# A change to a kernel

A Trainium2 kernel in raw Bass. Each change is traced through the code before it is run; then its result is given, and at the end why.

## The inputs

From the reference program:

~~~python
kernel_name = 'mk_vit_tower_d1_tok_img1024_r4_81ce07'
~~~

The reference program's inputs, by name, type and shape:

~~~text
x: float32 [8, 64, 64, 64]
L0_tok_w1: float32 [256, 1024]
L0_tok_b1: float32 [1024]
L0_tok_w2: float32 [1024, 256]
L0_tok_b2: float32 [256]
L0_tok_gamma: float32 [256]
L0_tok_beta: float32 [256]
L0_attn_in_proj_w: float32 [1288, 256]
L0_attn_conv_w: float32 [768, 1, 4]
L0_attn_conv_b: float32 [768]
L0_attn_norm_w: float32 [512]
L0_attn_out_proj_w: float32 [256, 512]
L0_attn_dt_bias: float32 [8]
L0_attn_A_log: float32 [8]
L0_attn_D_param: float32 [8]
L0_ffn_ln_gamma: float32 [256]
L0_ffn_ln_beta: float32 [256]
L0_ffn_fc1_q: int32 [256, 1024]
L0_ffn_fc1_scales: float32 [2, 1024]
L0_ffn_fc1_bias: float32 [1024]
L0_ffn_fc2_q: int32 [1024, 256]
L0_ffn_fc2_scales: float32 [8, 256]
L0_ffn_fc2_bias: float32 [256]
~~~

## The kernel

This version passes the check below. Parts that the changes do not touch are left out, as marked.

~~~python
from contextlib import ExitStack
import concourse.bass as bass
from concourse import mybir
ALU = mybir.AluOpType
ACT = mybir.ActivationFunctionType
F32 = mybir.dt.float32
F32R = mybir.dt.float32r
I32 = mybir.dt.int32
P = 128
EPS = 1e-5
class Count:
    def __init__(self, loop, per, extra):
# ... lines 13 to 30 left out
def at(value):
    return value.loop.register(value) if isinstance(value, Count) else value
def vit_tower(nc, x, tok_w1, tok_b1, tok_w2, tok_b2, tok_gamma, tok_beta, in_proj_w, conv_w, conv_b,
# ... lines 34 to 38 left out
    HID = tok_w1.shape[1]
    DM = tok_w2.shape[1]
    NH = dt_bias.shape[0]
    DI = out_proj_w.shape[1]
    HD = DI // NH
    NS = (conv_w.shape[0] - DI) // 2
    TAPS = conv_w.shape[2]
    HALO = TAPS - 1
    E_ALL = in_proj_w.shape[0]
    T = 2 * P
# ... lines 49 to 51 left out
    NT = HID // P
    KM = DM // P
    KI = DI // P
    NCV = conv_w.shape[0] // P
    RING = 4
    assert CIN * 4 == 2 * P and KM == 2 and NS == P and PER_B == 4 and fc1_q.shape[1] == HID
    ctx = ExitStack()
    with ctx:
        def sb(name, shape, dt=F32):
            return ctx.enter_context(nc.sbuf_tensor(name, shape, dt))
        def sem(name):
            return ctx.enter_context(nc.semaphore(name))
        w1 = [sb(f"w1_{p}", [P, KM, HID], F32R) for p in ("hi", "lo")]
        w2 = [sb(f"w2_{p}", [P, NT, DM], F32R) for p in ("hi", "lo")]
        win = [sb(f"win_{p}", [P, KM, E_ALL], F32R) for p in ("hi", "lo")]
        wout = [sb(f"wout_{p}", [P, KI, DM], F32R) for p in ("hi", "lo")]
        f1 = [sb(f"f1_{p}", [P, KM, HID], F32R) for p in ("hi", "lo")]
        f2 = [sb(f"f2_{p}", [P, NT, DM], F32R) for p in ("hi", "lo")]
        ident = sb("ident", [P, P])
# ... lines 71 to 73 left out
        b1c = sb("b1c", [P, NT])
        fcb = sb("fcb", [P, NT])
        fcb_raw = sb("fcb_raw", [P, NT])
        fcb_part = sb("fcb_part", [P, NT])
        cw = sb("cw", [P, NCV, TAPS])
        cb = sb("cb", [P, NCV])
        nw = sb("nw", [P, KI])
        lng = sb("lng", [P, KM])
        lnb = sb("lnb", [P, KM])
        gam = sb("gam", [P, DM])
        bet = sb("bet", [P, DM])
        b2r = sb("b2r", [P, DM])
        fb2 = sb("fb2", [P, DM])
        dpar = sb("dpar", [P, NH])
        dtb = sb("dtb", [P, 2, NH])
        alog = sb("alog", [P, 2, NH])
        expa = sb("expa", [P, 2, NH])
# ... lines 91 to 93 left out
        ffull = sb("ffull", [P, RING, T])
        hid = [sb(f"hid_{p}", [P, NT, T], F32R) for p in ("hi", "lo")]
        ytok = sb("ytok", [P, 2, DM])
        h1 = sb("h1", [P, 2, 2, DM])
        u = sb("u", [P, 2, DM])
        uT = [sb(f"uT_{p}", [P, KM, T], F32R) for p in ("hi", "lo")]
        raw = sb("raw", [P, NCV, HALO + T])
        acc = sb("acc", [P, 3, T])
        xc = sb("xc", [P, NCV, T])
        sz = sb("sz", [P, 2, DI])
# ... lines 104 to 117 left out
        dmat = sb("dmat", [P, NH, P])
        dlast = sb("dlast", [P, NH])
        S = sb("S", [P, DI])
        yb = sb("yb", [P, 2, DI])
# ... lines 122 to 127 left out
        res = sb("res", [P, 2, 2, DM])
        f = sb("f", [P, 2, DM])
        fT = [sb(f"fT_{p}", [P, KM, T], F32R) for p in ("hi", "lo")]
        ob = sb("ob", [P, 2, DM])
# ... lines 132 to 139 left out
        wide = [bank("wide0"), bank("wide1")]
        tmb = bank("tmb")
        trb = bank("trb")
        bcb = bank("bcb")
        yib = bank("yib")
        yxb = bank("yxb")
# ... lines 146 to 154 stand in the diff
        dequant = sem("dequant")
        w_turned = sem("w_turned")
        w_hi = sem("w_hi")
        w_lo = sem("w_lo")
        beta_product = sem("beta_product")
        fcb_ready = sem("fcb_ready")
# ... lines 161 to 260 left out
            return known(k, lambda i: i >= 1)
        def heads(ap):
# ... lines 263 to 276 stand in the diff
                return [[w[:, i, :] for w in w1]]
            if kind == "w2":
                return [[w[:, i * HALF:(i + 1) * HALF, :].rearrange("p k n -> p (k n)") for w in w2]]
            if kind == "win":
                e0, e1 = i * 4 * P, min((i + 1) * 4 * P, E_ALL)
                return [[w[:, k, e0:e1] for w in win] for k in range(KM)]
# ... lines 283 to 290 stand in the diff
            n_parts += len(parts(kind, i))
# ... lines 292 to 332 stand in the diff
        @block.sync
        def _(sp):
            def load_x(j, q):
                if not (isinstance(j, int) and j >= TILES):
                    wait(sp, xs_hi, j - 1)
                    wait(sp, xs_lo, j - 1)
                    if isinstance(j, int):
                        img = j // PER_B
                    else:
                        img = (j - q % PER_B) // PER_B
                    for a in range(2):
                        sp.dma_start(xin[q % 2][a * CIN:(a + 1) * CIN, :].rearrange("c (r w) -> c r w", w=WW),
                                     x_rows[a, img, q % PER_B]).then_inc(x_loaded[q % 2], 16)
# ... lines 346 to 351 stand in the diff
                    for a in range(2):
                        sp.dma_start(xin[q % 2][a * CIN:(a + 1) * CIN, :].rearrange("c (r w) -> c r w", w=WW),
                                     x_rows[a, bass.ds(k.loop.image + 2, 1), q][0]).then_inc(x_loaded[q % 2], 16)
                if has_prev(k):
                    for c in range(2):
                        g = 2 * (k - 1) + c
# ... lines 358 to 371 stand in the diff
                elif kind == "w2":
                    sp.dma_start(dst.rearrange("p (k n) -> p k n", n=DM),
                                 tok_w2[i * HALF * P:(i + 1) * HALF * P, :].rearrange("(k p) n -> p k n", p=P)).then_inc(s, 16)
                elif kind == "win":
                    rows = min(4 * P, E_ALL - i * 4 * P)
                    full = rows // P
                    sp.dma_start(dst[:, 0:full * DM].rearrange("p (k n) -> p k n", n=DM),
# ... lines 379 to 404 stand in the diff
        @block.gpsimd
        def _(pool):
            pool.memset(ident[:, :], 0.0).then_inc(ident_ready, 1)
            pool.memset(ident4[:, :, :], 0.0).then_inc(ident_ready, 1)
            pool.memset(notfirst[:, :], 1.0).then_inc(ident_ready, 1)
            pool.memset(zeros[:, :], 0.0).then_inc(ident_ready, 1)
            pool.memset(S[:, :], 0.0).then_inc(ident_ready, 1)
            pool.memset(mhalf[:, :], -0.5).then_inc(ident_ready, 1)
            pool.wait_ge(ident_ready, 6)
            pool.affine_select(out=ident[:, :], in_=ident[:, :], compare_op=ALU.not_equal, fill=1.0, base=0,
                               pattern=[[-1, P]], channel_multiplier=1).then_inc(ident_ready, 1)
            pool.affine_select(out=ident4[:, :, :], in_=ident4[:, :, :], compare_op=ALU.not_equal, fill=1.0,
                               base=0, pattern=[[0, 4], [-1, P]], channel_multiplier=1).then_inc(ident_ready, 1)
# ... lines 418 to 469 left out
            def residual(k, q, c):
# ... lines 471 to 473 left out
                pool.tensor_tensor(res[:, par, c, :], h2[:, c, :], x3[:, c, :], ALU.add).then_inc(res_steps, 1)
                pool.wait_ge(res_steps, at(2 * g + 1))
                pool.tensor_tensor(res[:, par, c, :], res[:, par, c, :], fb2[:, :], ALU.add).then_inc(res_steps, 1)
            def halo(j, q):
                wait(pool, taps, 3 * NCV * j)
                passed(pool)
                if q % PER_B == 0:
                    pool.memset(raw[:, :, 0:HALO], 0.0).then_inc(halo_ready, 1)
                else:
# ... lines 483 to 488 stand in the diff
                    decay_x(k, 0)
                    add_skip(k, 0)
# ... lines 491 to 506 left out
                if has_scan(k):
                    decay_x(k, 1)
                    skip_x(k, 1)
                    std_x3(k, 0)
# ... lines 511 to 538 stand in the diff
                wait(act, tok1_done, NT * j)
                act.activation(xs[0][:, :, :], xin[q % 2][:, :].rearrange("p (t b) -> p b t", b=2),
                               ACT.Copy).then_inc(xs_hi, 1)
            def x_and_b(k, c):
# ... lines 543 to 548 left out
                act.activation(btm[:, :], yib[:, 0:NS], ACT.Copy).then_inc(btm_done, 1)
# ... lines 550 to 555 left out
            def square(k, c):
# ... lines 557 to 560 left out
                act.activation(sq[:, :], yb[:, c, :], ACT.Square, accum_out=ssum[:, c:c + 1]).then_inc(sq_done, 1)
            def hidden(i, func, bias, done, full, full_done, hi_done, lo_done, hid_free, between):
                for n in range(NT + 1):
                    if n < NT:
                        act.wait_ge(done, at(NT * i + n + 1))
                        wait(act, lo_done, NT * i + n + 1 - RING)
                        act.activation(full[:, n % RING, :], wide[n % 2][:, 0:T], func,
                                       bias=bias[:, n:n + 1]).then_inc(full_done, 1)
                    if n >= 1:
                        if n == 1:
                            wait(act, *hid_free)
                        act.wait_ge(full_done, at(NT * i + n))
                        act.activation(hid[0][:, n - 1, :], full[:, (n - 1) % RING, :], ACT.Copy).then_inc(hi_done, 1)
                    between(n)
# ... lines 575 to 584 stand in the diff
                else:
                    for n in range(NT):
# ... lines 587 to 590 left out
                if has_prev(k):
                    act.wait_ge(fT_done, at(i + 1))
                    wait(act, fc1_done, NT * i)
                    act.activation(fT[0][:, :, :], yxb[:, :].rearrange("p (k t) -> p k t", t=T),
# ... lines 595 to 602 stand in the diff
                if has_next(k):
# ... lines 604 to 611 left out
                if has_next(k):
                    act.wait_ge(halo_ready, at(j + 1))
                    for n in range(NCV):
                        m = NCV * j + n
                        act.wait_ge(xbc_done, at(m + 1))
                        act.activation(raw[:, n, HALO:HALO + T], wide[n % 2][:, 0:T], ACT.Copy).then_inc(raw_done, 1)
                        wait(act, xc_done, m - 2)
                        act.activation(acc[:, n % 3, :], wide[n % 2][:, 0:T], ACT.Identity,
# ... lines 620 to 624 left out
                    for c in range(2):
                        act.wait_ge(z_done, at(2 * j + c + 1))
                        wait(act, gated, 2 * j - 1 + c)
                        act.activation(sz[:, c, :], wide[c][:, :], ACT.Silu).then_inc(sz_done, 1)
# ... lines 629 to 634 stand in the diff
                    act.activation(dex[:, :, :], dab[:, :, :], ACT.Exp, scale=-1.0).then_inc(dt_act, 1)
# ... lines 636 to 639 left out
                    act.activation(dec[:, :, :], da[:, :, :], ACT.Exp, scale=-1.0).then_inc(dt_act, 1)
                    act.preload_act_table_set("gelu_and_others")
            def conv_silu(k, j, n):
# ... lines 643 to 646 left out
                    wait(act, yinter_done, 2 * j)
# ... lines 648 to 653 stand in the diff
        def _(pe):
            def product(dst, pairs):
                n = len(pairs)
                for m, (lhs, rhs) in enumerate(pairs):
                    pe.matmul(dst, lhs[0], rhs[0], start=(m == 0), stop=False)
# ... lines 659 to 691 stand in the diff
                if c == 1:
# ... lines 693 to 699 left out
                for n in range(KI):
                    last = pe.transpose(trb[:, n * P:(n + 1) * P], xc[:, n, t], ident[:, :])
                last.then_inc(xT_done, 1)
                wait(pe, yb_done, g)
                pe.transpose(yib[:, 0:NS], xc[:, KI, t], ident[:, :]).then_inc(bT_done, 1)
# ... lines 705 to 709 left out
            def spread(k, q, c, half):
                g, par = 2 * k + c, q % 2
                wait(pe, scan_done, 2 * g + half)
                for h in range(4):
                    col = decz[:, par, c, half * 4 + h:half * 4 + h + 1]
                    last = pe.transpose(bcb[:, h * P:(h + 1) * P], col.to_broadcast([P, P]), ident[:, :])
                last.then_inc(bcast_done, 1)
            def scan_products(k, c):
# ... lines 718 to 726 left out
                for h in range(NH):
                    if h % 4 == 0:
                        pe.wait_ge(mask_done, at(2 * g + h // 4 + 1))
                    last = pe.matmul(yib[:, h * HD:(h + 1) * HD], dmat[:, h, :], xdt[:, h * HD:(h + 1) * HD],
# ... lines 731 to 737 left out
            def turn_y(k, c):
                g = 2 * k + c
                pe.wait_ge(gated, at(g + 1))
                for n in range(KI):
                    last = pe.transpose(trb[:, n * P:(n + 1) * P], yb[:, c, n * P:(n + 1) * P], ident[:, :])
# ... lines 743 to 761 left out
            def tok2(j, c):
                for m in range(NT):
                    pe.wait_ge(tok_lo, at(NT * j + m + 1))
                    last = product_part(tmb[:, 0:DM], hid, w2, m, c)
                last.then_inc(tok2_done, 1)
            def fc2(i, c):
                for m in range(NT):
                    pe.wait_ge(fc_lo, at(NT * i + m + 1))
                    last = product_part(tmb[:, 0:DM], hid, f2, m, c)
                last.then_inc(fc2_done, 1)
            def product_part(dst, lhs, rhs, m, c):
                for o, (a, b) in enumerate(((0, 0), (0, 1), (1, 0))):
                    last = pe.matmul(dst, lhs[a][:, m, c * P:(c + 1) * P], rhs[b][:, m, :],
                                     start=(m == 0 and o == 0), stop=(m == NT - 1 and o == 2))
                return last
            def turn_pair(dst, src):
                for n in range(KM):
                    for c in range(2):
                        last = pe.transpose(dst[:, n * T + c * P:n * T + (c + 1) * P], src[:, c, n * P:(n + 1) * P],
# ... lines 781 to 792 left out
            def step(k, q):
# ... lines 794 to 796 left out
                for n in range(NT):
                    if has_next(k):
# ... lines 799 to 802 left out
                        product(wide[n % 2][:, 0:T], [([w[:, m, n * P:(n + 1) * P] for w in w1], [v[:, m, :] for v in xs])
                                                      for m in range(KM)]).then_inc(tok1_done, 1)
# ... lines 805 to 812 left out
                            turn_products(k)
# ... lines 814 to 823 stand in the diff
                if has_prev(k):
                    pe.wait_ge(ya_done, at(2 * k + 1) if has_scan(k) else 2 * TILES)
                    pe.wait_ge(f_done, at(2 * i + 2))
                    turn_pair(yxb, f).then_inc(fT_done, 1)
# ... lines 828 to 833 stand in the diff
                        pe.wait_ge(y_stats, at(10 * j + 6))
# ... lines 835 to 840 stand in the diff
                    if has_prev(k):
                        if n >= 2:
                            pe.wait_ge(silu_done, at(NT * i + n - 1))
                        elif has_next(k):
                            pe.wait_ge(gelu_done, at(NT * j + NT + n - 1))
                        elif has_scan(k):
                            pe.wait_ge(sz_done, 2 * k + n + 1)
                        else:
                            pe.wait_ge(silu_done, NT * i + n - 1)
                        product(wide[n % 2][:, 0:T], [([w[:, m, n * P:(n + 1) * P] for w in f1], [v[:, m, :] for v in fT])
# ... lines 851 to 856 stand in the diff
                    pe.wait_ge(u_done, at(2 * j + 2))
# ... lines 858 to 862 left out
                if has_prev(k):
                    if has_scan(k):
                        pe.wait_ge(h2_stats, at(8 * k + 1))
                    else:
# ... lines 867 to 872 stand in the diff
                    if has_next(k):
                        pe.wait_ge(uT_lo, at(j + 1))
                    else:
                        pe.wait_ge(xtm_done, 2 * k + 2)
# ... lines 877 to 882 stand in the diff
                                       [([v[:, m, c * P:(c + 1) * P] for v in uT], [w[:, m, E_ALL - NH:E_ALL] for w in win])
                                        for m in range(KM)])
                    last.then_inc(dt_done, 1)
# ... lines 886 to 893 left out
                if has_next(k):
                    for n in range(4, NCV):
                        channels(k, j, n)
                    for c in range(2):
                        pe.wait_ge(tap0_done, at(NCV * j + NCV + c - 1))
                        product(wide[c][:, :], [([v[:, m, c * P:(c + 1) * P] for v in uT], [w[:, m, 0:DI] for w in win])
                                                for m in range(KM)]).then_inc(z_done, 1)
                if has_prev(k):
                    if has_scan(k):
                        pe.wait_ge(h2_stats, at(8 * k + 5))
# ... lines 904 to 932 stand in the diff
                                  ALU.subtract).then_inc(lo_done, 1)
            def scan(k, c, half):
                g, hs = 2 * k + c, slice(4 * half, 4 * half + 4)
# ... lines 936 to 939 left out
                dve.tensor_tensor_scan(dmat[:, hs, :].rearrange("p h t -> p (h t)"), bcb[:, :],
                                       ident4[:, :, :].rearrange("p h t -> p (h t)"), 0.0,
                                       ALU.mult, ALU.add).then_inc(scan_done, 1)
            def keep_last(k, c, half):
                g, hs = 2 * k + c, slice(4 * half, 4 * half + 4)
# ... lines 945 to 1048 left out
            def step(k, q):
                j, i = k + 1, k - 1
                for n in range(NT):
# ... lines 1052 to 1055 left out
                    if has_scan(k):
# ... lines 1057 to 1067 left out
                            mask(k, 0, 1)
                        if n == 6:
# ... lines 1070 to 1075 stand in the diff
                    state(k, q, 0)
                if has_next(k):
# ... lines 1078 to 1083 stand in the diff
                if has_prev(k):
                    dve.wait_ge(fT_hi, at(i + 1))
                    dve.tensor_tensor(fT[1][:, :, :], yxb[:, :].rearrange("p (k t) -> p k t", t=T), fT[0][:, :, :],
                                      ALU.subtract).then_inc(fT_lo, 1)
                if has_next(k):
                    make_h1(j, q + 1, 0)
# ... lines 1090 to 1095 stand in the diff
                if has_next(k):
                    make_h1(j, q + 1, 1)
# ... lines 1098 to 1100 left out
                rows = []
                if has_next(k):
                    rows.append(rows_h1(j, q + 1, 1))
# ... lines 1104 to 1109 stand in the diff
                    if has_prev(k):
                        hidden_lo(i, n, ffull, fc_hi, fc_lo)
                    if has_next(k) and n in (1, 4):
                        norm_u(j, q + 1, n // 4)
                    if has_scan(k) and n == 2:
                        scan(k, 1, 1)
# ... lines 1116 to 1121 stand in the diff
                if has_scan(k):
                    own_part(k, 1)
# ... lines 1124 to 1157 left out
            def convolve(j, n):
                seq = 3 * (NCV * j + n)
                for t in range(1, TAPS):
                    for m in (n, n + 1):
# ... lines 1162 to 1167 left out
                        dve.scalar_tensor_tensor(out=acc[:, m % 3, :], in0=raw[:, m, o:o + T],
                                                 scalar=cw[:, m, HALO - t:HALO - t + 1], in1=acc[:, m % 3, :],
                                                 op0=ALU.mult, op1=ALU.add).then_inc(taps, 1)
            def step_bias(j):
                dve.wait_ge(dt_done, at(j + 1))
                dve.tensor_tensor(dtr[:, :, :], bcb[:, 0:2 * NH].rearrange("p (c h) -> p c h", c=2), dtb[:, :, :],
                                  ALU.add).then_inc(dt_vec, 1)
            def time_steps(j, q):
                par = q % 2
                dve.wait_ge(dt_vec, at(4 * j + 1))
# ... lines 1178 to 1183 stand in the diff
                dve.tensor_scalar(decz[:, par, :, :], dec[:, :, :], notfirst[:, 0:1], None,
                                  ALU.mult).then_inc(dt_vec, 1)
            def multiply_up(k):
                dve.wait_ge(decT_done, at(k + 1))
                dve.tensor_tensor_scan(pT[:, :], tmb[0:2 * NH, 0:P], zeros[0:2 * NH, :], 1.0, ALU.mult,
                                       ALU.add).then_inc(pT_done, 1)
            def keep_products(k, q):
                dve.wait_ge(ppT_done, at(k + 1))
                dve.tensor_copy(pp[:, q % 2, :, :, :].rearrange("p a c h -> p (a c h)"),
                                tmb[:, P:P + 4 * NH]).then_inc(pp_done, 1)
            steps(dve, step)
_INS = ['x', 'L0_tok_w1', 'L0_tok_b1', 'L0_tok_w2', 'L0_tok_b2', 'L0_tok_gamma', 'L0_tok_beta',
        'L0_attn_in_proj_w', 'L0_attn_conv_w', 'L0_attn_conv_b', 'L0_attn_norm_w', 'L0_attn_out_proj_w',
        'L0_attn_dt_bias', 'L0_attn_A_log', 'L0_attn_D_param', 'L0_ffn_ln_gamma', 'L0_ffn_ln_beta',
        'L0_ffn_fc1_q', 'L0_ffn_fc1_scales', 'L0_ffn_fc1_bias', 'L0_ffn_fc2_q', 'L0_ffn_fc2_scales',
        'L0_ffn_fc2_bias']
_OUTS = [((8, 1024, 256), 'float32')]
def kernel(**inputs):
# ... lines 1202 to 1207 left out
    for name in _INS:
        a = _np.ascontiguousarray(inputs[name])
        arrays[f"in_{name}_dram"] = a
        args.append(nc.dram_tensor(f"in_{name}_dram", a.shape, _mybir.dt.from_np(a.dtype), kind="ExternalInput").ap())
    for i, (shape, dtype) in enumerate(_OUTS):
        dt = _mybir.dt.from_np(_np.dtype(dtype))
        args.append(nc.dram_tensor(f"out_{i}_dram", shape, dt, kind="ExternalOutput").ap())
# ... lines 1215 to 1218 left out
~~~

## The check

Each version is built for the chip and then run in the instruction-level simulator with its race detector on. The run must end, and the outputs must be finite and agree with the reference within bounds. A version can fail by a data race, a semaphore race, a deadlock, NaN or inf, wrong values, a read of memory that it has not written, or a refusal by the build. The simulator fills memory that was never written with NaN and refuses most reads of bytes that still belong to an earlier tile. The race detector takes semaphore waits and drains, with what follows from them, as order. Queue order serves between TensorE's matmuls and transposes, except in the row-tile case below; on another engine it does not order a compute instruction's write after an earlier compute instruction's read, whatever the distance. It also counts as data races, when nothing orders them, two engines on one PSUM bank and 32-partition quadrant, reads included; two matmuls from different row tiles of one tiling mode into one bank and quadrant; and two Pool instructions in which different Q7 cores both read or both write the same 16 partitions, the cores being counted from each operand's start partition. A wait on an engine's compute instruction covers its earlier compute instructions. Most reads of SBUF or PSUM bytes last written under another tensor's name are refused, padding included.

## Change 1, to the kernel above

~~~diff
--- before.py
+++ after.py
@@ -146,9 +146,11 @@
         dsb = bank("dsb")
         waits_passed = sem("waits_passed")
         x_loaded = [sem("x_loaded0"), sem("x_loaded1")]
+        tok_const_loaded = sem("tok_const_loaded")
         const_loaded = sem("const_loaded")
-        w_loaded = [sem("w_loaded0"), sem("w_loaded1")]
-        scale_loaded = [sem("scale_loaded0"), sem("scale_loaded1")]
+        w_loaded = [sem(f"w_loaded{n}") for n in range(8)]
+        fc_loaded = [sem(f"fc_loaded{n}") for n in range(3)]
+        scale_loaded = [sem(f"scale_loaded{n}") for n in range(3)]
         ident_ready = sem("ident_ready")
         const_ready = sem("const_ready")
         expa_ready = sem("expa_ready")
@@ -263,14 +265,11 @@
             return ap.rearrange("p (h d) -> p h d", h=NH)
         def per_head(ap):
             return ap.unsqueeze(2).to_broadcast([P, NH, HD])
-        stage = [dmat[:, :, :].rearrange("p h t -> p (h t)"), yb[:, :, :].rearrange("p c n -> p (c n)")]
-        scale_stage = [h1[:, :, :, :].rearrange("p a c n -> p (a c n)"),
-                       res[:, :, :, :].rearrange("p a c n -> p (a c n)")]
         W1ROWS = tok_w1.rearrange("(c a b) n -> a c b n", a=2, b=2)
         LOADS = []
         LOADS += [("w1", k) for k in range(KM)] + [("w2", k) for k in range(2)]
         LOADS += [("win", k) for k in range(3)] + [("wout", 0)]
-        LOADS += [("f1", k) for k in range(KM)] + [("f2", k) for k in range(2)]
+        LOADS += [("f1", k) for k in range(4)] + [("f2", k) for k in range(4)]
         HALF = NT // 2
         def parts(kind, i):
             if kind == "w1":
@@ -283,8 +282,8 @@
             if kind == "wout":
                 return [[w[:, k, :] for w in wout] for k in range(KI)]
             if kind == "f1":
-                return [[w[:, i, :] for w in f1]]
-            return [[w[:, i * HALF:(i + 1) * HALF, :].rearrange("p k n -> p (k n)") for w in f2]]
+                return [[w[:, i // 2, (i % 2) * 4 * P:(i % 2 + 1) * 4 * P] for w in f1]]
+            return [[w[:, 2 * i:2 * i + 2, :].rearrange("p k n -> p (k n)") for w in f2]]
         FIRST_PART, n_parts = [], 0
         for kind, i in LOADS:
             FIRST_PART.append(n_parts)
@@ -292,41 +291,57 @@
         FIRST_PART.append(n_parts)
         IN_FC = [n for n, (kind, _) in enumerate(LOADS) if kind in ("f1", "f2")]
         TURNED = [n for n, (kind, _) in enumerate(LOADS) if kind in ("win", "wout")]
+        flat2, flat3 = "p a b -> p (a b)", "p a b c -> p (a b c)"
+        stage = [raw[:, :, :].rearrange(flat2)[:, 0:HID], h1[:, :, :, :].rearrange(flat3),
+                 ffull[:, :, :].rearrange(flat2), res[:, :, :, :].rearrange(flat3),
+                 dmat[:, :, :].rearrange(flat2), yb[:, :, :].rearrange(flat2),
+                 xc[:, 0:3, :].rearrange(flat2), sz[:, :, :].rearrange(flat2)]
+        FC_SLOTS = 3
+        for n in range(len(IN_FC)):
+            stage.append([stage[2][:, 0:2 * DM], stage[2][:, 2 * DM:4 * DM],
+                          f[:, :, :].rearrange(flat2)][n % FC_SLOTS])
+        scale_stage = [stage[3][:, 0:2 * DM], stage[3][:, 2 * DM:4 * DM], ob[:, :, :].rearrange(flat2)]
+        turn_banks = [[yxb, yib], [bcb, dsb]]
         def part_source(n, p):
             kind, i = LOADS[n]
-            if kind == "win":
-                width = min(4 * P, E_ALL - i * 4 * P)
-                return wide[p][:, 0:width]
-            if kind == "wout":
-                return wide[p % 2][:, (p // 2) * DM:(p // 2 + 1) * DM]
-            return stage[n % 2]
+            if n in TURNED:
+                banks = turn_banks[TURNED.index(n) % 2]
+                if kind == "win":
+                    return banks[p][:, 0:min(4 * P, E_ALL - i * 4 * P)]
+                return banks[p % 2][:, (p // 2) * DM:(p // 2 + 1) * DM]
+            return stage[n]
         def load_count(n):
-            return 16 * sum(2 if LOADS[m][0] == "w1" or LOADS[m] == ("win", 2) else 1 for m in range(n % 2, n + 1, 2))
+            if n in IN_FC:
+                o = IN_FC.index(n)
+                return fc_loaded[o % FC_SLOTS], 16 * (o // FC_SLOTS + 1)
+            return w_loaded[n], 32 if LOADS[n][0] == "w1" or LOADS[n] == ("win", 2) else 16
         def part_scale(n, p):
             kind, i = LOADS[n]
             if kind == "wout":
                 return nw[:, p:p + 1]
             if kind == "f1":
-                return lng[:, i:i + 1]
+                return lng[:, i // 2:i // 2 + 1]
             return 0.5 if kind == "f2" else 1.0
         block = ctx.enter_context(nc.Block())
+        TOK_CONSTS = [
+            (b1c[:, :], tok_b1.rearrange("(n p) -> p n", p=P)),
+            (b2r[:, :], tok_b2.partition_broadcast(P)),
+            (gam[:, :], tok_gamma.partition_broadcast(P)),
+            (bet[:, :], tok_beta.partition_broadcast(P)),
+        ]
         CONSTS = [
-            (b1c[:, :], tok_b1.rearrange("(n p) -> p n", p=P)),
-            (fcb_raw[:, :], fc1_bias.rearrange("(n p) -> p n", p=P)),
             (cw[:, :, :], conv_w.rearrange("(n p) o k -> p n (o k)", p=P)),
             (cb[:, :], conv_b.rearrange("(n p) -> p n", p=P)),
-            (nw[:, :], norm_w.rearrange("(n p) -> p n", p=P)),
-            (lng[:, :], ln_gamma.rearrange("(n p) -> p n", p=P)),
-            (lnb[:, :], ln_beta.rearrange("(n p) -> p n", p=P)),
-            (gam[:, :], tok_gamma.partition_broadcast(P)),
-            (bet[:, :], tok_beta.partition_broadcast(P)),
-            (b2r[:, :], tok_b2.partition_broadcast(P)),
-            (fb2[:, :], fc2_bias.partition_broadcast(P)),
-            (dpar[:, :], D_param.partition_broadcast(P)),
             (dtb[:, 0, :], dt_bias.partition_broadcast(P)),
             (dtb[:, 1, :], dt_bias.partition_broadcast(P)),
             (alog[:, 0, :], A_log.partition_broadcast(P)),
             (alog[:, 1, :], A_log.partition_broadcast(P)),
+            (nw[:, :], norm_w.rearrange("(n p) -> p n", p=P)),
+            (dpar[:, :], D_param.partition_broadcast(P)),
+            (lng[:, :], ln_gamma.rearrange("(n p) -> p n", p=P)),
+            (lnb[:, :], ln_beta.rearrange("(n p) -> p n", p=P)),
+            (fcb_raw[:, :], fc1_bias.rearrange("(n p) -> p n", p=P)),
+            (fb2[:, :], fc2_bias.partition_broadcast(P)),
         ]
         x_rows = x.rearrange("i c (t r a) w -> a i t c r w", a=2, r=ROWS)
         out_rows = out.rearrange("i (t p) n -> (i t) p n", p=P)
@@ -346,6 +361,9 @@
             def step(k, q):
                 if isinstance(k, int):
                     load_x(k + 4, q)
+                    if k == 0:
+                        for o in range(FC_SLOTS, len(IN_FC)):
+                            load_fc(o)
                 else:
                     wait(sp, xs_hi, k + 3)
                     wait(sp, xs_lo, k + 3)
@@ -358,14 +376,26 @@
                         sp.wait_ge(out_ready, at(g + 1))
                         dst = out_rows[g] if isinstance(k, int) else out_rows[bass.ds(g.loop.image * g.per + g.extra, 1)][0]
                         sp.dma_start(dst, ob[:, c, :]).then_inc(out_stored[c], 16)
-            for j in range(2):
-                load_x(j, j)
-            for n, (kind, i) in enumerate(LOADS):
-                if n >= 2:
-                    sp.wait_ge(w_lo, at(FIRST_PART[n - 1]))
-                if n - 2 in IN_FC and LOADS[n - 2][0] == "f1":
-                    sp.wait_ge(beta_product, at(IN_FC.index(n - 2) + 1))
-                dst, s = stage[n % 2], w_loaded[n % 2]
+            def load_fc(o):
+                n, slot = IN_FC[o], o % FC_SLOTS
+                kind, i = LOADS[n]
+                if o >= FC_SLOTS:
+                    sp.wait_ge(w_lo, FIRST_PART[n - FC_SLOTS + 1])
+                    if o - FC_SLOTS < 4:
+                        sp.wait_ge(beta_product, o - FC_SLOTS + 1)
+                dst, s, sdst = stage[n].bitcast(I32), fc_loaded[slot], scale_stage[slot]
+                if kind == "f1":
+                    rows, cols = slice((i // 2) * P, (i // 2 + 1) * P), slice((i % 2) * 4 * P, (i % 2 + 1) * 4 * P)
+                    sp.dma_start(dst, fc1_q[rows, cols]).then_inc(s, 16)
+                    sp.dma_start(sdst, fc1_scales[i // 2][cols].partition_broadcast(P)).then_inc(scale_loaded[slot], 16)
+                else:
+                    sp.dma_start(dst.rearrange("p (k n) -> p k n", n=DM),
+                                 fc2_q[2 * i * P:2 * (i + 1) * P, :].rearrange("(k p) n -> p k n", p=P)).then_inc(s, 16)
+                    sp.dma_start(sdst.rearrange("p (k n) -> p k n", n=DM),
+                                 fc2_scales[2 * i:2 * (i + 1), :].partition_broadcast(P)).then_inc(scale_loaded[slot], 16)
+            load_x(0, 0)
+            for n, (kind, i) in enumerate(LOADS[:IN_FC[0]]):
+                dst, s = stage[n], w_loaded[n]
                 if kind == "w1":
                     for a in range(2):
                         sp.dma_start(dst[a * CIN:(a + 1) * CIN, :], W1ROWS[a, :, i, :]).then_inc(s, 16)
@@ -379,26 +409,21 @@
                                  in_proj_w[i * 4 * P:(i * 4 + full) * P, :].rearrange("(k p) n -> p k n", p=P)).then_inc(s, 16)
                     if rows % P:
                         sp.dma_start(dst[0:NH, full * DM:(full + 1) * DM], in_proj_w[E_ALL - NH:E_ALL, :]).then_inc(s, 16)
-                elif kind == "wout":
+                else:
                     sp.dma_start(dst.rearrange("p (k n) -> p k n", n=DI),
                                  out_proj_w.rearrange("(k p) n -> p k n", p=P)).then_inc(s, 16)
-                else:
-                    o = IN_FC.index(n)
-                    if o >= 2:
-                        sp.wait_ge(dequant, at(o - 1))
-                    sdst = scale_stage[o % 2]
-                    if kind == "f1":
-                        sp.dma_start(dst.bitcast(I32), fc1_q[i * P:(i + 1) * P, :]).then_inc(s, 16)
-                        sp.dma_start(sdst, fc1_scales[i].partition_broadcast(P)).then_inc(scale_loaded[o % 2], 16)
-                    else:
-                        sp.dma_start(dst.bitcast(I32).rearrange("p (k n) -> p k n", n=DM),
-                                     fc2_q[i * HALF * P:(i + 1) * HALF * P, :].rearrange("(k p) n -> p k n", p=P)).then_inc(s, 16)
-                        sp.dma_start(sdst.rearrange("p (k n) -> p k n", n=DM),
-                                     fc2_scales[i * HALF:(i + 1) * HALF, :].partition_broadcast(P)).then_inc(scale_loaded[o % 2], 16)
-                if n == 0:
+                if n == 3:
+                    for dst, src in TOK_CONSTS:
+                        sp.dma_start(dst, src, allow_slow_non_contiguous=True).then_inc(tok_const_loaded, 16)
+                if n == 6:
                     for dst, src in CONSTS:
                         sp.dma_start(dst, src, allow_slow_non_contiguous=True).then_inc(const_loaded, 16)
+                if n == 7:
+                    load_x(1, 1)
             load_x(2, 2)
+            sp.wait_ge(w_lo, FIRST_PART[4])
+            for o in range(FC_SLOTS):
+                load_fc(o)
             steps(sp, step)
             for c in range(2):
                 sp.wait_ge(out_stored[c], at(16 * TILES))
@@ -483,6 +508,8 @@
                     pool.tensor_copy(raw[:, :, 0:HALO], raw[:, :, T:T + HALO]).then_inc(halo_ready, 1)
             def step(k, q):
                 j = k + 1
+                if k == 0:
+                    pool.wait_ge(const_loaded, 16 * len(CONSTS))
                 if has_scan(k):
                     scale_x(k, q, 0)
                     skip_x(k, 0)
@@ -511,28 +538,28 @@
                     add_skip(k, 1)
                     decay_state(k, q, 1)
                     inverse_rms(k, 1)
+                    if k == 0:
+                        pool.wait_ge(dequant, len(IN_FC))
+                        pool.wait_ge(const_ready, 1)
                     residual(k, q, 0)
                     std_h2(k, 1)
                     std_x3(k, 1)
                     residual(k, q, 1)
             split_x(0, 0)
-            pool.wait_ge(const_ready, at(1))
-            pool.wait_ge(dequant, at(len(IN_FC)))
             steps(pool, step)
         @block.scalar
         def _(act):
-            act.wait_ge(const_loaded, at(16 * len(CONSTS)))
-            act.activation(expa[:, :, :], alog[:, :, :], ACT.Exp).then_inc(expa_ready, 1)
-            for n, (kind, i) in enumerate(LOADS):
+            def split_load(n):
+                kind, i = LOADS[n]
                 for p, (hi, lo) in enumerate(parts(kind, i)):
                     if n in TURNED:
-                        act.wait_ge(w_turned, at(TURNED.index(n) + 1))
-                        if p >= 2:
-                            act.wait_ge(w_lo, FIRST_PART[n] + p - 1)
+                        act.wait_ge(w_turned, TURNED.index(n) + 1)
                     elif n in IN_FC:
-                        act.wait_ge(dequant, at(IN_FC.index(n) + 1))
+                        act.wait_ge(dequant, IN_FC.index(n) + 1)
                     else:
-                        act.wait_ge(w_loaded[n % 2], at(load_count(n)))
+                        act.wait_ge(*load_count(n))
+                    if kind == "wout" and p >= 2:
+                        act.wait_ge(w_lo, FIRST_PART[n] + p - 1)
                     act.activation(hi, part_source(n, p), ACT.Copy, scale=part_scale(n, p)).then_inc(w_hi, 1)
             def split_x(j, q):
                 act.wait_ge(x_loaded[q % 2], at(32 * count_pairs(j, q)))
@@ -575,10 +602,14 @@
             def step(k, q):
                 j, i = k + 1, k - 1
                 def in_tok1(n):
+                    if k == -1 and n in (3, 6):
+                        split_load(1 + n // 3)
                     if has_scan(k) and n == 1:
                         x_and_b(k, 0)
                     if n == NT - 1:
                         act.preload_act_table_set("silu_and_others")
+                if k == -1:
+                    act.wait_ge(tok_const_loaded, 16 * len(TOK_CONSTS))
                 if has_next(k):
                     hidden(j, ACT.Gelu, b1c, tok1_done, hfull, gelu_done, tok_hi, tok_lo,
                            (fc2_done, 2 * (j - 2)), in_tok1)
@@ -595,8 +626,16 @@
                                    ACT.Copy).then_inc(fT_hi, 1)
                 if has_scan(k):
                     x_and_b(k, 1)
+                if k == -1:
+                    for n in TURNED:
+                        if n == TURNED[-1]:
+                            act.wait_ge(const_loaded, 16 * len(CONSTS))
+                        split_load(n)
                 if known(k, lambda i: i + 2 < TILES):
                     split_x(k + 2, q + 2)
+                if k == 0:
+                    for n in IN_FC:
+                        split_load(n)
                 if has_prev(k):
                     hidden(i, ACT.Silu, fcb, fc1_done, ffull, silu_done, fc_hi, fc_lo,
                            (tok2_done, 2 * j + 2) if has_next(k) else (fc2_done, 2 * i), lambda n: None)
@@ -629,6 +668,8 @@
                     for n in range(NCV - 2, NCV):
                         conv_silu(k, j, n)
                     act.preload_act_table_set("natural_log_exp_and_others")
+                    if k == -1:
+                        act.activation(expa[:, :, :], alog[:, :, :], ACT.Exp).then_inc(expa_ready, 1)
                     act.wait_ge(dt_vec, at(4 * j + 1))
                     act.activation(dab[:, :, :], dtr[:, :, :], ACT.Abs).then_inc(dt_act, 1)
                     act.wait_ge(dt_act, at(4 * j + 1))
@@ -648,6 +689,8 @@
                 act.activation(xc[:, n, :], acc[:, n % 3, :], ACT.Silu).then_inc(xc_done, 1)
             def count_pairs(j, q):
                 return j // 2 + 1 if isinstance(j, int) else Count(j.loop, j.per // 2, j.extra // 2 + 1)
+            split_load(0)
+            split_load(1)
             split_x(0, 0)
             steps(act, step)
         @block.tensor
@@ -659,33 +702,36 @@
                     pe.matmul(dst, lhs[0], rhs[1], start=False, stop=False)
                     last = pe.matmul(dst, lhs[1], rhs[0], start=False, stop=(m == n - 1))
                 return last
-            pe.wait_ge(ident_ready, 9)
-            for n, (kind, i) in enumerate(LOADS):
-                if n in TURNED:
-                    pe.wait_ge(w_loaded[n % 2], at(load_count(n)))
-                    if TURNED.index(n):
-                        pe.wait_ge(w_lo, at(FIRST_PART[n]))
-                    if kind == "win":
-                        rows = min(4 * P, E_ALL - i * 4 * P)
-                        src = stage[n % 2].rearrange("p (k n) -> p k n", n=DM)
-                        for kt in range(KM):
-                            for t in range(0, rows, P):
-                                h = min(P, rows - t)
-                                last = pe.transpose(wide[kt][:, t:t + h], src[0:h, t // P, kt * P:(kt + 1) * P],
-                                                    ident[0:h, 0:h])
-                    else:
-                        src = stage[n % 2].rearrange("p (k n) -> p k n", n=DI)
-                        for kt in range(KI):
-                            for t in range(KM):
-                                o = (kt // 2) * DM + t * P
-                                last = pe.transpose(wide[kt % 2][:, o:o + P], src[:, t, kt * P:(kt + 1) * P],
-                                                    ident[:, :])
-                    last.then_inc(w_turned, 1)
-                elif kind == "f1":
-                    pe.wait_ge(dequant, at(IN_FC.index(n) + 1))
-                    for t in range(NT):
-                        last = pe.matmul(tmb[:, i * NT + t:i * NT + t + 1], stage[n % 2][:, t * P:(t + 1) * P],
-                                         lnb[:, i:i + 1], start=True, stop=True)
+            def turn_load(n):
+                kind, i = LOADS[n]
+                banks = turn_banks[TURNED.index(n) % 2]
+                pe.wait_ge(*load_count(n))
+                if TURNED.index(n) >= 2:
+                    pe.wait_ge(w_lo, FIRST_PART[n - 1])
+                if kind == "win":
+                    rows = min(4 * P, E_ALL - i * 4 * P)
+                    src = stage[n].rearrange("p (k n) -> p k n", n=DM)
+                    for kt in range(KM):
+                        for t in range(0, rows, P):
+                            h = min(P, rows - t)
+                            last = pe.transpose(banks[kt][:, t:t + h], src[0:h, t // P, kt * P:(kt + 1) * P],
+                                                ident[0:h, 0:h])
+                else:
+                    src = stage[n].rearrange("p (k n) -> p k n", n=DI)
+                    for kt in range(KI):
+                        for t in range(KM):
+                            o = (kt // 2) * DM + t * P
+                            last = pe.transpose(banks[kt % 2][:, o:o + P], src[:, t, kt * P:(kt + 1) * P],
+                                                ident[:, :])
+                last.then_inc(w_turned, 1)
+            def beta_share():
+                pe.wait_ge(const_loaded, 16 * len(CONSTS))
+                for i in range(4):
+                    pe.wait_ge(dequant, i + 1)
+                    for t in range(4):
+                        o = (i // 2) * NT + (i % 2) * 4 + t
+                        last = pe.matmul(yxb[:, o:o + 1], stage[IN_FC[i]][:, t * P:(t + 1) * P],
+                                         lnb[:, i // 2:i // 2 + 1], start=True, stop=True)
                     last.then_inc(beta_product, 1)
             def prepare(k, q, c):
                 g, par, t = 2 * k + c, q % 2, slice(c * P, (c + 1) * P)
@@ -814,10 +860,15 @@
                 if has_scan(k):
                     scan_products(k, 0)
                     state_product(k, 0)
+                if k == -1:
+                    turn_load(TURNED[0])
+                    pe.wait_ge(w_lo, FIRST_PART[4])
                 if has_next(k):
                     if has_scan(k):
                         pe.wait_ge(pp_done, at(k + 1))
                     tok2(j, 0)
+                if k == -1:
+                    turn_load(TURNED[1])
                 if has_scan(k):
                     pe.wait_ge(xtm_done, at(2 * k + 1))
                     turn_y(k, 0)
@@ -828,6 +879,9 @@
                 if has_next(k):
                     pe.wait_ge(y_stats, at(10 * j + 1))
                     tok2(j, 1)
+                if k == -1:
+                    turn_load(TURNED[2])
+                    turn_load(TURNED[3])
                 if has_scan(k):
                     prepare(k, q, 1)
                     if has_next(k):
@@ -835,6 +889,8 @@
                     else:
                         pe.wait_ge(pp_done, k + 1)
                     out_proj(k, 0)
+                if k == 1:
+                    pe.wait_ge(w_lo, FIRST_PART[-1])
                 if has_prev(k):
                     pe.wait_ge(fT_lo, at(i + 1))
                 for n in range(NT):
@@ -851,6 +907,9 @@
                                                       for m in range(KM)]).then_inc(fc1_done, 1)
                     if has_scan(k) and n == 2:
                         spread(k, q, 1, 1)
+                if k == 0:
+                    beta_share()
+                    pe.wait_ge(fcb_ready, 2)
                 if has_scan(k):
                     scan_products(k, 1)
                 if has_next(k):
@@ -867,6 +926,8 @@
                         pe.wait_ge(out_ready, 2 * i)
                     fc2(i, 0)
                 if has_next(k):
+                    if k == -1:
+                        pe.wait_ge(w_lo, FIRST_PART[7])
                     pe.wait_ge(uT_lo, at(j + 1))
                     channels(k, j, 0)
                 if has_scan(k):
@@ -877,6 +938,8 @@
                     turn_y(k, 1)
                 if has_next(k):
                     channels(k, j, 1)
+                    if k == -1:
+                        pe.wait_ge(w_lo, FIRST_PART[8])
                     wait(pe, scan_done, 4 * j)
                     for c in range(2):
                         last = product(bcb[:, c * NH:(c + 1) * NH],
@@ -904,29 +967,28 @@
                     else:
                         pe.wait_ge(out_ready, 2 * i + 1)
                     fc2(i, 1)
-            pe.wait_ge(w_lo, at(FIRST_PART[-1]))
-            pe.wait_ge(fcb_ready, at(2))
+            pe.wait_ge(ident_ready, 9)
+            pe.wait_ge(w_lo, FIRST_PART[2])
             steps(pe, step)
         @block.vector
         def _(dve):
-            dve.wait_ge(const_loaded, at(16 * len(CONSTS)))
-            dve.tensor_scalar(fb2[:, :], fb2[:, :], 0.5, None, ALU.mult).then_inc(const_ready, 1)
-            dve.wait_ge(expa_ready, at(1))
-            for n, (kind, i) in enumerate(LOADS):
-                if n in IN_FC:
-                    o = IN_FC.index(n)
-                    dve.wait_ge(w_loaded[n % 2], at(load_count(n)))
-                    dve.wait_ge(scale_loaded[o % 2], 16 * (o // 2 + 1))
-                    dve.scalar_tensor_tensor(out=stage[n % 2], in0=stage[n % 2].bitcast(I32), scalar=-128.0,
-                                             in1=scale_stage[o % 2], op0=ALU.add, op1=ALU.mult).then_inc(dequant, 1)
+            def dequantise(n):
+                o = IN_FC.index(n)
+                dve.wait_ge(*load_count(n))
+                dve.wait_ge(scale_loaded[o % FC_SLOTS], 16 * (o // FC_SLOTS + 1))
+                dve.scalar_tensor_tensor(out=stage[n], in0=stage[n].bitcast(I32), scalar=-128.0,
+                                         in1=scale_stage[o % FC_SLOTS], op0=ALU.add, op1=ALU.mult).then_inc(dequant, 1)
+            def split_load(n):
+                kind, i = LOADS[n]
                 for p, (hi, lo) in enumerate(parts(kind, i)):
-                    dve.wait_ge(w_hi, at(FIRST_PART[n] + p + 1))
+                    dve.wait_ge(w_hi, FIRST_PART[n] + p + 1)
                     dve.scalar_tensor_tensor(out=lo, in0=part_source(n, p), scalar=part_scale(n, p), in1=hi,
                                              op0=ALU.mult, op1=ALU.subtract).then_inc(w_lo, 1)
-            dve.wait_ge(beta_product, at(KM))
-            dve.tensor_tensor(fcb_part[:, :], fcb_raw[:, :], tmb[:, 0:NT], ALU.add).then_inc(fcb_ready, 1)
-            dve.wait_ge(fcb_ready, at(1))
-            dve.tensor_tensor(fcb[:, :], fcb_part[:, :], tmb[:, NT:2 * NT], ALU.add).then_inc(fcb_ready, 1)
+            def fc1_bias_sum():
+                dve.wait_ge(beta_product, 4)
+                dve.tensor_tensor(fcb_part[:, :], fcb_raw[:, :], yxb[:, 0:NT], ALU.add).then_inc(fcb_ready, 1)
+                dve.wait_ge(fcb_ready, 1)
+                dve.tensor_tensor(fcb[:, :], fcb_part[:, :], yxb[:, NT:2 * NT], ALU.add).then_inc(fcb_ready, 1)
             def hidden_lo(j, n, full, hi_done, lo_done):
                 dve.wait_ge(hi_done, at(NT * j + n + 1))
                 dve.tensor_tensor(hid[1][:, n, :], full[:, n % RING, :], hid[0][:, n, :],
@@ -1070,6 +1132,11 @@
                             keep_products(k, q)
                     if has_prev(k) and n == 3:
                         norm_f(i, 1)
+                    if k == -1 and n in (3, 6):
+                        split_load(1 + n // 3)
+                if k == -1:
+                    split_load(TURNED[0])
+                    dve.wait_ge(tok_const_loaded, 16 * len(TOK_CONSTS))
                 if has_scan(k):
                     own_part(k, 0)
                     gate(k, 0)
@@ -1078,6 +1145,8 @@
                     make_y(j, 0)
                     moments(rows_y(j, 0))
                     centre_y(j, 0)
+                if k == -1:
+                    split_load(TURNED[1])
                 if has_scan(k):
                     mean_square(k, 0)
                     y_lo(k, 0)
@@ -1090,6 +1159,8 @@
                     make_y(j, 1)
                     moments(rows_h1(j, q + 1, 0), rows_y(j, 1))
                     centre_y(j, 1)
+                if k == -1:
+                    split_load(TURNED[2])
                 if has_scan(k):
                     scan(k, 1, 0)
                     keep_last(k, 1, 0)
@@ -1104,6 +1175,12 @@
                 if has_scan(k):
                     rows.append(rows_h2(k, 0))
                 moments(*rows)
+                if k == -1:
+                    dve.wait_ge(const_loaded, 16 * len(CONSTS))
+                    split_load(TURNED[3])
+                if k == 0:
+                    dve.tensor_scalar(fb2[:, :], fb2[:, :], 0.5, None, ALU.mult).then_inc(const_ready, 1)
+                    dequantise(IN_FC[0])
                 for n in range(NT):
                     if has_scan(k) and n == NT - 1:
                         from_state(k, q, 1)
@@ -1116,6 +1193,12 @@
                         keep_last(k, 1, 1)
                     if has_scan(k) and n == 3:
                         mask(k, 1, 1)
+                    if k == 0 and n == 4:
+                        for m in IN_FC:
+                            if m + 1 in IN_FC:
+                                dequantise(m + 1)
+                            split_load(m)
+                        fc1_bias_sum()
                     if has_scan(k) and n == 5:
                         make_x3(k, 0)
                         moments(rows_x3(k, 0))
@@ -1178,6 +1261,8 @@
                 dve.wait_ge(dt_act, at(4 * j + 3))
                 dve.scalar_tensor_tensor(out=dtt[:, par, :, :], in0=dtr[:, :, :], scalar=0.0, in1=dln[:, :, :],
                                          op0=ALU.max, op1=ALU.add).then_inc(dt_vec, 1)
+                if j == 0:
+                    dve.wait_ge(expa_ready, 1)
                 dve.wait_ge(dt_vec, at(4 * j + 2))
                 dve.tensor_tensor(da[:, :, :], dtt[:, par, :, :], expa[:, :, :], ALU.mult).then_inc(dt_vec, 1)
                 dve.wait_ge(dt_act, at(4 * j + 4))
~~~

### Trace

1. Hunks, in order.
- Semaphores: `tok_const_loaded`, eight `w_loaded`, three `fc_loaded`, three `scale_loaded`.
- `LOADS`: f1 and f2 go from two pieces each to four. `parts` and `part_scale` follow.
- Staging moves to `raw`, `h1`, `ffull`, `res`, `dmat`, `yb`, `xc`, `sz`, then three slots in `ffull` and `f`. Scales go to `res` and `ob`. Turns go to `yxb`/`yib` and `bcb`/`dsb`.
- Constants are split into `TOK_CONSTS` and `CONSTS`.
- SP: `load_fc`, a new load order, a wait for `w_lo` at `FIRST_PART[4]`.
- Pool: waits on `dequant` and `const_ready` move into step 0, where a wait on `const_loaded` is added.
- Scalar: `split_load` as a function, called before the steps for loads 0 and 1, and inside the steps for the others. `expa` moves into step -1.
- Tensor: `turn_load` and `beta_share` move into steps -1 and 0. The front wait becomes `FIRST_PART[2]`, with other `w_lo` waits later.
- Vector: `dequantise`, `split_load` and `fc1_bias_sum` become functions, called inside `step`. The old prologue loop is removed.

2. Part numbers. w1 gives one part for each of two loads, w2 one for each of two, win two for each of three, wout KI parts. So `FIRST_PART` starts 0, 1, 2, 3, 4, 6, 8, 10. IN_FC is loads 8 to 15, with slots 0, 1, 2, 0, 1, 2, 0, 1.

3. Is each `w_loaded` threshold met? w1 issues two DMAs of 16, and `load_count` asks for 32. ("win", 2) issues a second DMA for the last rows and also asks for 32. The others ask for 16. One semaphore for each load also keeps one DMA's partial increments from filling another's count, the hazard the Trainium skill describes for DMAs sharing a semaphore. This closes.

4. FC slots: can SP overwrite a slot too early? For o = 3, n = 11, SP waits for `FIRST_PART[9]`, so load 8 has been split, and for `beta_product` 1, so the matmul has read it. The scale slot was read by the dequantise of load 8, before that split on the same engine, and its `w_lo` wait covers the earlier instruction. DVE dequantises load 11 at m = 10, after splitting loads 8 and 9. No cycle arises here: `beta_share` needs only `dequant` and `const_loaded`, and it stands after the `spread` at n == 2 that the DVE's scan needs.

5. `res` and `f` reuse. Pool waits for `dequant` at 8 before `residual` writes `res`. DVE reads of `f` in its splits are followed by `dve.wait_ge(fcb_ready, 1)`, its own later instruction, so a later DVE write of `f` is ordered. Both hold.

6. Start of the pipeline: who supplies the front wait of the tensor queue? The added lines are `pe.wait_ge(ident_ready, 9)`, `pe.wait_ge(w_lo, FIRST_PART[2])`, ahead of the unchanged `steps(pe, step)`. The value is 2. Six memsets plus later Pool work gave `ident_ready` 9 in the passing code, and that part is not changed. `w_lo` at 2 must come from splits of loads 0 and 1.

7. Every printed increment of `w_lo` is in the vector block: `op0=ALU.mult, op1=ALU.subtract).then_inc(w_lo, 1)` inside `split_load`. The removed loop ran it for every load before the steps. Its calls now are:
- `split_load(1 + n // 3)` for n in (3, 6): loads 2 and 3;
- `split_load(TURNED[0])` through `split_load(TURNED[3])`: loads 4 to 7;
- `split_load(m)` for m in IN_FC: loads 8 to 15.

Loads 0 and 1 are missing. The scalar block does end with `split_load(0)`, `split_load(1)`, `split_x(0, 0)`, but that is the scalar function, which increments `w_hi`. The vector block ends with the unchanged `steps(dve, step)`.

8. Could left-out lines make the missing call? The DVE `split_load` is a name new in this diff, so an unchanged line cannot call it. Could a hunk be absent? Offsets: the hunk at 904 starts at 967 (+63) and shrinks by one, giving +62; 1070 starts at 1132 (+62), grows by five; 1078 starts at 1145 (+67). The last, 1178 to 1261, is +83, matching 1116 to 1193 (+77) plus six. Nothing is hidden between them.

9. Can the vector engine still get `w_lo` to 2 from loads 2 and 3? Load 2 needs `w_hi` at `FIRST_PART[2] + 0 + 1` = 3. The scalar engine raises `w_hi` to 2 before the steps. Its third increment comes from `in_tok1(3)`, called by `between(n)` in `hidden`. Before that, at n = 0, stands `act.wait_ge(done, at(NT * i + n + 1))`, which is `tok1_done` >= 1. Only the tensor engine's first tok1 product gives that, and it is behind the `w_lo` wait. So `w_hi` stays at 2 and `w_lo` at 0, whatever lines 1052 to 1055 hold.

10. The other queues: SP stops at `sp.wait_ge(w_lo, FIRST_PART[4])`, value 4. Scalar stops at `tok1_done`. Vector stops at or before its `w_hi` wait for load 2. Tensor stops before its first step. The cycle is tensor on vector, vector on scalar, scalar on tensor.

11. Does something fail earlier? The stage for load 0 is `raw`, whose halo columns Pool clears in step -1. Pool first runs `split_x(0, 0)`, whose body is left out; the scalar split of x follows both w1 splits in its queue. No printed line shows an unordered access ahead of the stop, and w1's lo halves are never read because no matmul starts.

12. Forecast: the w1 lo split on the vector engine was lost with the prologue, and the tensor queue waits for two increments nothing can give. This is certain on every schedule. Other reuse checks closed or lie behind this point, so the run should stop in a deadlock.

Verdict before the run: it deadlocks (chance of passing: 3 in 100).

### Result

The version deadlocked.

~~~text
DeadlockException: Deadlock detected!
simulate(): machine quiescent with 30 timeline(s) still parked — deadlock:
  core 0 I-10749: parked on SemWait { wait: SyncWait { sync_type: semaphore, id: 132, ant_name: Some("tok_hi"), wait_mode: sem_ge_imm, wait_value: Some(1), wait_reg: None }, receive_overhead_ns: 7 }
  core 0 I-1474: parked on SemWait { wait: SyncWait { sync_type: semaphore, id: 130, ant_name: Some("tok1_done"), wait_mode: sem_ge_imm, wait_value: Some(1), wait_reg: None }, receive_overhead_ns: 8 }
[cut]
~~~

## Trying a fix

Step 7 found it; steps 9 and 10 give the cycle. Message, cut: I-1474 awaits `tok1_done` 1, the scalar stop; I-10749 awaits `tok_hi` 1, in vector's `hidden_lo(0)`. Repair: vector splits loads 0 and 1; Pool awaits them before clearing halos in `raw`, load 0's stage.

~~~diff
--- before.py
+++ after.py
@@ -547,4 +547,5 @@
                     residual(k, q, 1)
             split_x(0, 0)
+            pool.wait_ge(w_lo, FIRST_PART[2])
             steps(pool, step)
         @block.scalar
@@ -1277,4 +1278,6 @@
                 dve.tensor_copy(pp[:, q % 2, :, :, :].rearrange("p a c h -> p (a c h)"),
                                 tmb[:, P:P + 4 * NH]).then_inc(pp_done, 1)
+            split_load(0)
+            split_load(1)
             steps(dve, step)
 _INS = ['x', 'L0_tok_w1', 'L0_tok_b1', 'L0_tok_w2', 'L0_tok_b2', 'L0_tok_gamma', 'L0_tok_beta',
~~~

Scalar supplies `w_hi` 1 and 2 from DMAs alone, so vector now reaches `w_lo` 2 before its first step and the tensor queue starts. Part order matches `FIRST_PART`. The Pool wait needs only those same splits, so it adds no cycle, and it orders the halo memset after the vector read of `raw`. Reuse of banks or staging in left-out lines, never reached before, remains the main risk. Chance of passing: 82 in 100.

The patched version passed the check.

The run confirms that the two calls free the tensor queue; the patched version was not run on a chip. The patch cures the fault and gives up no part of the change. `FIRST_PART[2]` orders slightly more than the halo clear needs: load 1 stages in `h1`, so `FIRST_PART[1]` covers `raw`. No run left the Pool wait out, so the need for it is read from the code. "in vector's `hidden_lo(0)`" guesses at left-out lines; the message names no engine.

## Why change 1 failed

The rule comes from the code: a wait needs increments that do not depend on it. Before the change the vector prologue split all loads ahead of the steps, so even a tensor wait for `FIRST_PART[-1]` was met, and `raw` staged no weights. A chip would hang too: the semaphore values come from the code, not from a checker rule.

The trace in hindsight. Steps 7 and 9 decided it and hold: the calls cover 14 of 16 loads, and no way out is left through loads 2 and 3. The message fits step 10, whose "at or before its `w_hi` wait" leaves room for a vector stop at `tok_hi`. Step 11 rested partly on the left-out body of `split_x`. It noted the `raw` halo clear but not that the missing vector read would need ordering against it; the patched version adds a wait there. The pass also bears out the reuse checks of steps 4 and 5, which lay behind the stop.

To carry over. When a prologue loop over all loads is broken into calls placed inside the steps, list for each engine which load indices its own function is called with, and match that list to every wait on the semaphore it raises. Where a staging buffer is reused, each restored read also needs ordering against the next writer.
